# A change to a kernel

A Trainium2 kernel in raw Bass. Each change is traced through the code before it is run; then its result is given, and at the end why.

## The inputs

From the reference program:

~~~python
kernel_name = 'mk_flamingo_gated_d1_seqx_r4_dd8f09'
~~~

The reference program's inputs, by name, type and shape:

~~~text
x: float32 [8, 256, 256]
ctx_1024: float32 [8, 120, 256]
g_xattn: float32 [1]
g_ffn: float32 [1]
L0_xattn_Wq: float32 [256, 16, 16]
L0_xattn_Wk: float32 [256, 4, 16]
L0_xattn_Wv: float32 [256, 4, 16]
L0_xattn_Wo: float32 [16, 256]
L0_ffn_gate_w: float32 [8, 256]
L0_ffn_gate_up_proj: float32 [8, 2048, 256]
L0_ffn_down_proj: float32 [8, 256, 1024]
~~~

## The kernel

This version passes the check below. Parts that the changes do not touch are left out, as marked.

~~~python
from contextlib import ExitStack
import numpy as np
import concourse.bass as bass
from concourse import mybir
F32 = mybir.dt.float32
F32R = mybir.dt.float32r
BF16 = mybir.dt.bfloat16
I32 = mybir.dt.int32
U32 = mybir.dt.uint32
ALU = mybir.AluOpType
ACT = mybir.ActivationFunctionType
AX = mybir.AxisListType
P = 128
B, S, D = 8, 256, 256
A = 120
KVH, GROUPS, HD = 4, 4, 16
E, I = 8, 1024
T = B * S
NT = T // P
TB = S // P
KC = D // P
HR = 2 * HD
EPS = 1e-5
NBLK = (2 * T + E * (P - 1)) // P
NCOL = NBLK + 5
FULL = 2 * T // P
PAIRS = (FULL - 1) // 2
HALF = I // 2
JH = HALF // P
GU = KC * 2 * I
DN = (I // P) * D
RING = 4
CODES = 8 * (E - 2) + 7
PIECE = GU // 2
CHUNK = 512
assert DN == PIECE
CAP = T + P
SLOTS = E * CAP // P
META = E
XW = D + E + 2
RSTD, SHIFT = E, E + 1
KEEP = 16
HO = HD + 1
OW = KVH * HO
SETS = ((0, 1), (2, 3), (4, 5), (6,), (7,))
KEYS = ((0, 1), (1, 4), (4, 8))
SET_OF = {b: g for g, s in enumerate(SETS) for b in s}
ENDS = {s[-1]: g for g, s in enumerate(SETS)}
NS = len(SETS)
OT_AT = TB * OW
RANK_AT = KVH * A
KO = KVH * HD + E
INV_AT = D + E
PICKS = 2 * TB
DEPTH = 4
BY_POOL = 2
WOG_AT = 160
CONSTS = {}
def _const_columns():
    at = 0
    for name, n in (("ident", P), ("kcos", A), ("ksin", A), ("rope", S), ("before", P), ("prio", E),
                    ("base", E), ("limits", E * NT), ("earlier", E * E), ("blocks", NCOL),
                    ("first", E), ("alone", E), ("second", E), ("place", P), ("begin", SLOTS + 1), ("token", NT),
                    ("filler", 1)):
        CONSTS[name] = (at, at + n)
        at += n
    return at
NCONST = _const_columns()
NKV = 2 * KC * P + KC * KVH * HD + KC * E + 2
NWQ = KC * GROUPS * P
def build_program(nc, x_d, xT_d, ctx_d, kvw_d, wq_d, wo_d, woT_d, gu_d, dn_d, const_d, out_d):
    rows_d = nc.dram_tensor("rows_scratch", (T + P, XW), F32, kind="Internal").ap()
    ctx = ExitStack()
    with ctx:
        def sb(name, shape, dt=F32):
            return ctx.enter_context(nc.sbuf_tensor(name, shape, dt))
        def sem(name):
            return ctx.enter_context(nc.semaphore(name))
# ... lines 79 to 93 left out
        stats = sb("stats", [P, NT, 6])
        stats2 = sb("stats2", [P, NT, 6])
        mv = sb("mv", [P, NT, 2])
        mv2 = sb("mv2", [P, NT, 2])
        rs = sb("rs", [P, NT])
        vareps = sb("vareps", [P, 4, 2 * TB])
        mean_rstd = sb("mean_rstd", [P, 2, 2 * TB])
        expo = sb("expo", [P, 1])
        qrot = sb("qrot", [P, 2, S])
        negmax = sb("negmax", [P, TB, KVH])
        shift = sb("shift", [P, TB, KVH])
        rden = sb("rden", [P, TB, KVH])
        on = sb("on", [P, TB, KVH, HD])
        heads = sb("heads", [P, NWQ])
        raw_wq = heads[:, :].rearrange("p (c g n) -> p c g n", c=KC, g=GROUPS)
        wq = raw_wq[:, :, 0, :]
        probsT = heads[0:A, :].rearrange("a (h s) -> a h s", h=KVH)
        oT = sb("oT", [KO, S])
        tg = sb("tg", [P, 2])
        top = sb("top", [P, NT, E])
# ... lines 114 to 142 left out
        last_block = sb("last_block", [P, 1], I32)
        count_area = area[:, 0:E * NT]
        by_block = area[:, E * NT:E * NT + NCOL * E].rearrange("p (s e) -> p s e", e=E)
        by_base = area[:, E * NT + NCOL * E:E * NT + 2 * NCOL * E].rearrange("p (s e) -> p s e", e=E)
        by_piece = area[:, E * NT + 2 * NCOL * E:E * NT + 4 * NCOL * E].rearrange("p (n s e) -> p n s e", n=2, e=E)
        wraw = sb("wraw", [P, GU + DN])
        gu = sb("gu", [P, 2, 2, GU], F32R)
        dn = sb("dn", [P, 2, 2, DN], F32R)
        early = gu[:, 1, :, :].rearrange("p q n -> p (q n)").bitcast(F32)
        kbd = early[:, 0:B * KVH * A].rearrange("p (b h a) -> p b h a", b=B, h=KVH)
        krot = early[:, B * KVH * A:B * (KVH + 1) * A].rearrange("p (b a) -> p b a", b=B)
        probs = early[:, B * (KVH + 1) * A:(B * (KVH + 1) + 2 * TB * KVH) * A]\
            .rearrange("p (q j h a) -> p q j h a", q=2, j=TB, h=KVH)
        hits = dn[:, 1, :, :].rearrange("p q n -> p (q n)").bitcast(F32)
        at = DEPTH * PICKS * (SLOTS + 1)
        upto = hits[:, 0:at].rearrange("p (q i n) -> p q i n", q=DEPTH, i=PICKS)
        places = [hits[:, at + q * PICKS * P:at + (q + 1) * PICKS * P] for q in range(DEPTH - 1)]
        assert at + (DEPTH - 1) * PICKS * P <= 2 * DN
        at = E * NT + 2 * NCOL * E
        places.append(area[:, at:at + PICKS * P])
        at_place = [ap.rearrange("p (i n) -> p i n", i=PICKS) for ap in places]
# ... lines 164 to 167 left out
        at = 0
# ... lines 169 to 181 left out
        hT = sb("hT", [P, 2, 2, JH * P], F32R)
        misc = ctx.enter_context(nc.psum_tensor("misc", [P, 512], F32))
        qbank = ctx.enter_context(nc.psum_tensor("qbank", [P, 512], F32))
        sc = ctx.enter_context(nc.psum_tensor("sc", [P, TB, 512], F32))
        pT = ctx.enter_context(nc.psum_tensor("pT", [P, TB, 512], F32))
        att = ctx.enter_context(nc.psum_tensor("att", [P, TB, 512], F32))
        bank = [misc[:, :], qbank[:, :]] + [sc[:, i, :] for i in range(TB)] + [pT[:, i, :] for i in range(TB)] + [att[:, i, :] for i in range(TB)]
        o_ps = misc[:, 0:TB * OW].rearrange("p (j h d) -> p j h d", j=TB, h=KVH)
        oT_ps = misc[0:KO, OT_AT:OT_AT + S]
        def score_ps(j):
            return sc[:, j, 0:KVH * A].rearrange("p (h a) -> p h a", h=KVH)
        inv_ps = att[:, 0, INV_AT:INV_AT + SLOTS + 1]
        rank_ps = sc[:, 0, RANK_AT:RANK_AT + 4 * E].rearrange("p (t e) -> p t e", e=E)
        def c(name, n=P):
            a, b = CONSTS[name]
            return const[0:n, a:b]
        ident = c("ident")
        const_in, masks_in, wkv_in, wq_in, wo_in, woT_in = (
            sem(n) for n in ("const_in", "masks_in", "wkv_in", "wq_in", "wo_in", "woT_in"))
        ctx_in = [sem(f"ctx_in{g}") for g in range(3)]
# ... lines 202 to 206 left out
        k_psum, krot_ready, kbd_ready, v_psum, v_ready = (sem(n) for n in ("k_psum", "krot_ready", "kbd_ready", "v_psum", "v_ready"))
        moments1, moments2, rs_ready, rstd2_ready = (
            sem(n) for n in ("moments1", "moments2", "rs_ready", "rstd2_ready"))
        q_psum, qrot_ready, s_psum, shift_ready, exp_done = (
            sem(n) for n in ("q_psum", "qrot_ready", "s_psum", "shift_ready", "exp_done"))
# ... lines 212 to 233 left out
        def gu_part(where, part, col, n):
            flat = gu[:, :, :, :].rearrange("p s q n -> p (s q n)")
            return flat[:, bass.ds(where * (2 * GU) + (part * GU + col), n)]
        def dn_part(where, part, col, n):
            flat = dn[:, :, :, :].rearrange("p s q n -> p (s q n)")
            return flat[:, bass.ds(where * (2 * DN) + (part * DN + col), n)]
        def piece_of(where, part, p):
            return gu_part(where, part, p * PIECE, PIECE) if p < 2 else dn_part(where, part, 0, DN)
        def chunk_of(part, p, n):
            if p < 2:
                return gu[:, 0, part, p * PIECE + n * CHUNK:p * PIECE + (n + 1) * CHUNK]
            return dn[:, 0, part, n * CHUNK:(n + 1) * CHUNK]
        def tiles_of(g):
            return TB * SETS[g][0], TB * (SETS[g][-1] + 1)
        x_v = x_d[0:T, :].rearrange("(t p) d -> p t d", p=P)
        SPAN = 2 * S
        EARLY_CONST = CONSTS["before"][0]
        def load_xT(eng, g):
            eng.dma_start(xT_all[:, :, SPAN * g:SPAN * (g + 1)], xT_d[:, :, SPAN * g:SPAN * (g + 1)])\
               .then_inc(xT_in[g], 16)
        def load_x(eng, b):
            eng.dma_start(x[:, TB * b:TB * b + TB, :], x_v[:, TB * b:TB * b + TB, :]).then_inc(x_in[b], 16)
# ... lines 256 to 263 left out
            def load_piece(q):
                e, p = divmod(q, 3)
                if e >= 1:
                    sp.wait_ge(w_lo, q - 2)
                src = gu_d[e][:, p * PIECE:(p + 1) * PIECE] if p < 2 else dn_d[e]
                sp.dma_start(wraw[:, p * PIECE:(p + 1) * PIECE], src).then_inc(w_in[p], 16)
# ... lines 270 to 285 left out
            def store_rows(g):
                a, z = TB * SETS[g][0], TB * (SETS[g][-1] + 1)
                sp.wait_ge(row_ready, g + 1)
                sp.wait_ge(rstd2_ready, z)
                sp.dma_start(rows_v[:, a:z, :], x[:, a:z, :]).then_inc(rows_out, 16)
# ... lines 291 to 306 left out
        def _(pool):
# ... lines 308 to 310 left out
            nc.gpsimd.memset(v[:, :, :, :], 1.0).then_inc(fills, 1)
            nc.gpsimd.memset(kbd[:, 0:4, :, :], 0.0).then_inc(fills, 1)
            nc.gpsimd.memset(kbd[:, 4:8, :, :], 0.0).then_inc(fills, 1)
            pool.sem_inc(y_free, RING)
            pool.wait_ge(fills, 6)
            def split_low(e, p):
                pool.wait_ge(w_hi, 3 * e + (p + 1))
                where = e & 1
                nc.gpsimd.tensor_tensor(piece_of(where, 1, p), wraw[:, p * PIECE:(p + 1) * PIECE],
                                        piece_of(where, 0, p), ALU.subtract).then_inc(w_lo, 1)
            def split_low_first(p):
                pool.wait_ge(w_hi, p + 1)
                for n in range(PIECE // CHUNK):
                    nc.gpsimd.tensor_tensor(chunk_of(1, p, n), wraw[:, p * PIECE + n * CHUNK:p * PIECE + (n + 1) * CHUNK],
                                            chunk_of(0, p, n), ALU.subtract).then_inc(w_lo_first, 1)
            n_step = [0]
            def power(var, b, n, out, sig):
                tmp = vareps[:, n_step[0] % 4, 0:TB * n]
                n_step[0] += 1
                nc.gpsimd.tensor_scalar(tmp, var[:, TB * b:TB * (b + n), 1], EPS, None, ALU.add).then_inc(pool_step, 1)
                pool.wait_ge(pool_step, n_step[0])
                nc.gpsimd.tensor_tensor(out, tmp, expo[:, 0:1].broadcast_to([P, TB * n]), ALU.pow).then_inc(sig, n)
            def score_scale(b, n):
                pool.wait_ge(moments1, TB * (b + n))
                power(mv, b, n, rs[:, TB * b:TB * (b + n)], rs_ready)
            def second_norm(g):
                a, n = SETS[g][0], len(SETS[g])
                pool.wait_ge(moments2, TB * (a + n))
                rstd = x[:, TB * a:TB * (a + n), D + RSTD]
                power(mv2, a, n, rstd, rstd2_ready)
                pool.wait_ge(rstd2_ready, 2 * a + n)
                tmp = mean_rstd[:, g % 2, 0:TB * n]
                n_step[0] += 1
                nc.gpsimd.tensor_tensor(tmp, mv2[:, TB * a:TB * (a + n), 0], rstd, ALU.mult).then_inc(pool_step, 1)
                pool.wait_ge(pool_step, n_step[0])
                nc.gpsimd.tensor_scalar(x[:, TB * a:TB * (a + n), D + SHIFT], tmp, -1.0, None, ALU.mult)\
                  .then_inc(rstd2_ready, n)
            def share_out(g):
                a, z = tiles_of(g)
                n = z - a
                pool.wait_ge(chosen_ready, g + 1)
                pool.wait_ge(odds_ready, g + 1)
                n_step[0] += 1
                nc.gpsimd.tensor_tensor(wpart[:, 0:n, :, :], pick[:, a:z, :, :],
                                        odds[:, a:z, :].rearrange("p t (k o) -> p t k o", o=1).broadcast_to([P, n, 2, E]),
                                        ALU.mult).then_inc(pool_step, 1)
                pool.wait_ge(pool_step, n_step[0])
                nc.gpsimd.tensor_tensor(x[:, a:z, D:D + E], wpart[:, 0:n, 0, :], wpart[:, 0:n, 1, :], ALU.add)\
                  .then_inc(row_ready, 1)
            def place_values(g):
                a, z = tiles_of(g)
                pool.wait_ge(slot_ready, g + 1)
                nc.gpsimd.tensor_tensor(
                    value[:, a:z, :], c("token")[:, a:z].rearrange("p (t o) -> p t o", o=1).broadcast_to([P, z - a, 2]),
                    place[:, a:z, :], ALU.subtract).then_inc(value_ready, 1)
                pool.wait_ge(value_ready, g + 1)
            def mark_places(b, n):
                if b >= DEPTH:
                    pool.wait_ge(inverted, b - DEPTH + 1)
                for i in range(n):
                    t, k = TB * b + i // 2, i % 2
                    ins = nc.gpsimd.tensor_scalar(at_place[b % DEPTH][:, i, :], c("place"), place[:, t, k:k + 1],
                                                  value[:, t, k:k + 1], ALU.is_equal, ALU.mult)
                ins.then_inc(hits_ready, 1)
            score_scale(0, 1)
            score_scale(1, 1)
# ... lines 377 to 397 left out
            def column(s):
                return pool.value_load(tab[0:1, 4, bass.ds(s, 1)], min_val=0, max_val=SLOTS - 1)
            def keep_index(into, s, i):
                nc.gpsimd.tensor_copy(into[:, i:i + 1], token_at[:, bass.ds(column(s), 1)]).then_inc(index_kept, 1)
            def gather(s, q, index):
                if not isinstance(s, int) or s >= 2:
                    pool.wait_ge(x_staged, s - 1)
                    pool.wait_ge(weights_kept, s - 1)
                pool.sem_inc(index_settled, 1)
                nc.gpsimd.indirect_dma_start(out=xg[:, q, :], out_offset=None, in_=rows_d,
                                             in_offset=bass.IndirectOffsetOnAxis(ap=index, axis=0))                  .then_inc(x_loaded[q], 16)
            def scatter(n, r, index):
                pool.wait_ge(y_out, n + 1)
                pool.sem_inc(index_settled, 1)
                nc.gpsimd.indirect_dma_start(
                    out=out_d, out_offset=bass.IndirectOffsetOnAxis(ap=index, axis=0),
                    in_=y[:, r, :], in_offset=None, compute_op=ALU.add).then_inc(y_added, 16)
            def middle_piece(s):
                v = pool.value_load(tab[0:1, 1, bass.ds(s, 1)], min_val=0, max_val=CODES)
                with pool.If(v > 0):
                    split_low((v >> 3) + 1, 1)
            def end_pieces(s):
                v = pool.value_load(tab[0:1, 2, bass.ds(s, 1)], min_val=0, max_val=CODES)
                with pool.If(v > 0):
                    for p in range(3):
                        with pool.If((v & (1 << p)) > 0):
                            split_low((v >> 3) + 1, p)
            def step(s, r):
                middle_piece(s)
                pool.wait_ge(index_kept, s * 2 + 4)
                here, ahead = (r + 1) % RING, (r + 2) % RING
                scatter(s - 1, r, index_out[:, r:r + 1])
                gather(s + 4, here % 2, index_in[:, here:here + 1])
                keep_index(index_out, s, here)
                keep_index(index_in, s + 5, ahead)
                end_pieces(s)
                pool.wait_ge(y_added, 16 * s)
                pool.sem_inc(y_free, 1)
# ... lines 436 to 457 left out
            SURE = (FULL - 1) // RING
# ... lines 459 to 461 left out
            def steps_while_used(s, r, n):
                used = pool.value_load(tab[0:1, 3, bass.ds(s, 1)], min_val=0, max_val=1)
                with pool.If(used > 0):
                    step(s, r)
                    if n > 1:
                        steps_while_used(s + 1, (r + 1) % RING, n - 1)
            ROUNDS = (NBLK - 1) // RING
# ... lines 469 to 478 left out
        def _(act):
            def load_ctx(g):
                a, z = KEYS[g][0] * A, KEYS[g][1] * A
                act.dma_start(ctxT[:, :, a:z], ctx_d[:, :, a:z]).then_inc(ctx_in[g], 16)
# ... lines 483 to 490 left out
            def split_high(e, p):
                act.wait_ge(w_in[p], (e + 1) * 16)
                where = e & 1
                nc.scalar.activation(piece_of(where, 0, p), wraw[:, p * PIECE:(p + 1) * PIECE],
                                     ACT.Copy).then_inc(w_hi, 1)
            def exponentials(b, j):
                act.wait_ge(shift_ready, TB * b + j + 1)
                if b >= 2:
                    act.wait_ge(pT_psum, TB * (b - 2) + j + 1)
                t = TB * b + j
                for hh in range(KVH):
                    ins = nc.scalar.activation(probs[:, b % 2, j, hh, :], score_ps(j)[:, hh, :], ACT.Exp,
                                               bias=shift[:, j, hh:hh + 1], scale=rs[:, t:t + 1])
                ins.then_inc(exp_done, 1)
            def copy_pT(b, j):
                act.wait_ge(pT_psum, TB * b + j + 1)
                if b >= 1:
                    act.wait_ge(o_psum, b)
                nc.scalar.activation(probsT[:, :, P * j:P * (j + 1)], pT[0:A, j, :].rearrange("a (h s) -> a h s", h=KVH),
                                     ACT.Copy).then_inc(pT_copied, 1)
            def copy_v(n, b0, b1, src):
                act.wait_ge(v_psum, n)
                act.wait_ge(fills, 4)
                nc.scalar.activation(v[:, b0:b1, :, 0:HD].rearrange("a b h d -> a (b h) d"),
                                     src.rearrange("a (n d) -> a n d", d=HD), ACT.Copy).then_inc(v_ready, 1)
            def place_keys(g):
                b0, b1 = KEYS[g]
                act.wait_ge(krot_ready, g + 1)
                act.wait_ge(fills, 6)
                for hh in range(KVH):
                    rows = slice(HR * hh, HR * (hh + 1))
                    ins = nc.scalar.activation(kbd[rows, b0:b1, hh, :], krot[rows, b0:b1, :], ACT.Copy)
                ins.then_inc(kbd_ready, 1)
            def copy_oT(b):
                act.wait_ge(oT_psum, b + 1)
                if b >= 1:
                    act.wait_ge(att_psum, b)
                nc.scalar.activation(oT[:, :], oT_ps, ACT.Copy).then_inc(oT_ready, 1)
            def second_odds(g):
                act.wait_ge(gap_ready, g + 1)
                act.wait_ge(rstd2_ready, 2 * SETS[g][0] + len(SETS[g]))
                for t in range(TB * SETS[g][0], TB * (SETS[g][-1] + 1)):
                    ins = nc.scalar.activation(odds[:, t, :], gaps[:, t, :], ACT.Exp, scale=x[:, t, D + RSTD:D + RSTD + 1])
                ins.then_inc(odds_ready, 1)
            place_keys(0)
            exponentials(0, 0)
# ... lines 537 to 556 left out
            def stage(s, q):
                act.wait_ge(x_loaded[q], 16 * ((s >> 1) + 1))
                nc.scalar.activation(xs[:, :], xg[:, q, 0:D], ACT.Identity, scale=xg[:, q, D + RSTD:D + RSTD + 1],
                                     bias=xg[:, q, D + SHIFT:D + SHIFT + 1]).then_inc(x_staged, 1)
                nc.scalar.activation(meta[:, bass.ds((s & (KEEP - 1)) * META, META)], xg[:, q, D:D + META], ACT.Copy)\
                  .then_inc(weights_kept, 1)
            def x_high(s, par):
                act.wait_ge(xT_made, s + 1)
                nc.scalar.activation(xT[:, par, 0, :, :].rearrange("p c t -> p (c t)"), bank[7][:, 0:D],
                                     ACT.Copy).then_inc(xT_hi, 1)
            def gate(s, hf):
                act.wait_ge(gu_made, 2 * s + hf + 1)
                if not isinstance(s, int) or s >= 1:
                    act.wait_ge(h_made, 2 * s + hf - 1)
                nc.scalar.activation(silu[:, hf, :], bank[2 * hf][:, :], ACT.Silu).then_inc(silu_made, 1)
            def h_high(s, hf):
                act.wait_ge(hT_made, 2 * s + hf + 1)
                nc.scalar.activation(hT[:, hf, 0, :], bank[4 + hf][:, :], ACT.Copy).then_inc(hT_hi, 1)
            def middle_piece(s):
                v = act.value_load(tab[0:1, 1, bass.ds(s, 1)], min_val=0, max_val=CODES)
                with act.If(v > 0):
                    split_high((v >> 3) + 1, 1)
            def end_pieces(s):
                v = act.value_load(tab[0:1, 2, bass.ds(s, 1)], min_val=0, max_val=CODES)
                with act.If(v > 0):
                    if not isinstance(s, int) or s >= 1:
                        act.wait_ge(y_made, s)
                    for p in range(3):
                        with act.If((v & (1 << p)) > 0):
                            split_high((v >> 3) + 1, p)
            def step(s, par, first=False):
                gate(s, 0)
                if not first:
                    h_high(s - 1, 1)
                x_high(s + 1, 1 - par)
                stage(s + 2, par)
                if not first:
                    middle_piece(s)
                gate(s, 1)
                h_high(s, 0)
                end_pieces(s)
# ... lines 598 to 605 left out
            def steps_while_used(i, u):
                s = i * 4 + (FULL - 1 + u)
                used = act.value_load(tab[0:1, 3, bass.ds(s, 1)], min_val=0, max_val=1)
                with act.If(used > 0):
                    step(s, (FULL - 1 + u) % 2)
                    if u < 3:
                        steps_while_used(i, u + 1)
# ... lines 613 to 620 left out
        def _(pe):
            wka_v, wkb_v, wv_v, gw_v = (w.rearrange("p (c n) -> p c n", c=KC) for w in (wka, wkb, wv, gw))
            def project_keys(g, to_a, to_b):
                pe.wait_ge(ctx_in[g], 16)
                if g >= 1:
                    pe.wait_ge(krot_ready, g)
                a, z = KEYS[g][0] * A, KEYS[g][1] * A
                for to, w in ((to_a, wka_v), (to_b, wkb_v)):
                    for k in range(KC):
                        mm = nc.tensor.matmul(to[:, 0:z - a], w[:, k, :], ctxT[:, k, a:z],
                                              start=(k == 0), stop=(k == KC - 1))
                mm.then_inc(k_psum, 1)
            def project_values(b0, b1, to):
                for b in range(b0, b1):
                    for k in range(KC):
                        mm = nc.tensor.matmul(to[:, (b - b0) * 64:(b - b0 + 1) * 64], ctxT[:, k, b * A:(b + 1) * A],
                                              wv_v[:, k, :], start=(k == 0), stop=(k == KC - 1))
                mm.then_inc(v_psum, 1)
            def warm_up(n):
                for _ in range(n):
                    nc.tensor.matmul(qbank[:, 0:P], ones[:, :], ones[:, :], start=True, stop=True)
            def stay_warm(n):
                for _ in range(n):
                    nc.tensor.matmul(sc[:, 1, :], ident, const[:, 0:512], start=True, stop=True)
            def project_q(g):
                pe.wait_ge(xT_in[g], 16)
                if g >= 1:
                    pe.wait_ge(qrot_ready, 2 * g)
                for k in range(KC):
                    mm = nc.tensor.matmul(qbank[:, :], wqc[:, k, :], xT_all[:, k, SPAN * g:SPAN * (g + 1)],
                                          start=(k == 0), stop=(k == KC - 1))
                mm.then_inc(q_psum, 1)
            def scores(b, j):
                if j == 0:
                    pe.wait_ge(qrot_ready, b + 1)
                    pe.wait_ge(kbd_ready, 1 if b < KEYS[0][1] else 2 if b < KEYS[1][1] else 3)
                if b >= 1:
                    pe.wait_ge(exp_done, TB * (b - 1) + j + 1)
                nc.tensor.matmul(sc[:, j, 0:KVH * A], qrot[:, b % 2, P * j:P * (j + 1)],
                                 kbd[:, b, :, :].rearrange("p h a -> p (h a)"), start=True, stop=True).then_inc(s_psum, 1)
            def transpose_probs(b, j):
                pe.wait_ge(exp_done, TB * b + j + 1)
                if b >= 1:
                    pe.wait_ge(pT_copied, TB * (b - 1) + j + 1)
                for hh in range(KVH):
                    mm = nc.tensor.transpose(pT[0:A, j, P * hh:P * (hh + 1)], probs[:, b % 2, j, hh, :], ident)
                mm.then_inc(pT_psum, 1)
            def mix_values(b, j):
                if b >= 1:
                    pe.wait_ge(oT_ready, b)
                pe.wait_ge(pT_copied, TB * b + j + 1)
                for hh in range(KVH):
                    mm = nc.tensor.matmul(o_ps[:, j, hh, :], probsT[:, hh, P * j:P * (j + 1)], v[:, b, hh, :],
                                          start=True, stop=True)
                if j == TB - 1:
                    mm.then_inc(o_psum, 1)
            def transpose_o(b):
                pe.wait_ge(on_ready, b + 1)
                for k in range(KC):
                    nc.tensor.matmul(misc[KVH * HD:KO, OT_AT:OT_AT + S], gc[:, k, :], xT_all[:, k, S * b:S * (b + 1)],
                                     start=(k == 0), stop=(k == KC - 1))
                for j in range(TB):
                    mm = nc.tensor.transpose(misc[0:KVH * HD, OT_AT + P * j:OT_AT + P * (j + 1)],
                                             on[:, j, :, :].rearrange("p h d -> p (h d)"), ident)
                mm.then_inc(oT_psum, 1)
            def attend(b, j):
                pe.wait_ge(oT_ready, b + 1)
                if b == 0:
                    pe.wait_ge(krot_ready, 3)
                    pe.wait_ge(wo_ready, 2)
                else:
                    pe.wait_ge(x2_ready, b)
                mm = nc.tensor.matmul(att[:, j, 0:D + E], oT[:, P * j:P * (j + 1)], wo[:, :], start=True, stop=True)
                if j == TB - 1:
                    mm.then_inc(att_psum, 1)
            def ranks(g):
                a, z = TB * SETS[g][0], TB * (SETS[g][-1] + 1)
                n = z - a
                wide = n + (z == NT)
                if g >= 1:
                    pe.wait_ge(slot_ready, g)
                pe.wait_ge(exp_done, TB * min(SETS[g][-1] + 3, B) - 1)
                out = rank_ps[:, 0:wide, :].rearrange("p t e -> p (t e)")
                nc.tensor.matmul(out, ones_bf[:, :], base_bf[:, :, :].broadcast_to([P, wide, E]), start=True, stop=False)
                for t in range(a):
                    nc.tensor.matmul(out, ones_bf[:, :], chosen[:, t:t + 1, :].broadcast_to([P, wide, E]),
                                     start=False, stop=False)
                pe.wait_ge(chosen_ready, g + 1)
                for t in range(a, z):
                    later = a + wide - (t + 1)
                    if later:
                        nc.tensor.matmul(rank_ps[:, t + 1 - a:wide, :].rearrange("p t e -> p (t e)"), ones_bf[:, :],
                                         chosen[:, t:t + 1, :].broadcast_to([P, later, E]), start=False, stop=False)
                nc.tensor.matmul(out, before_bf[:, :], chosen[:, a:a + wide, :].rearrange("p t e -> p (t e)"),
                                 start=False, stop=True).then_inc(rank_psum, 1)
            def invert(b, first, last):
                pe.wait_ge(hits_ready, b + 1)
                if b == B - 1:
                    pe.wait_ge(last_hits, 1)
                pe.wait_ge(upto_ready, b + 1)
                for i in range(PICKS):
                    mm = nc.tensor.matmul(inv_ps, at_place[b % DEPTH][:, i, :], upto[:, b % DEPTH, i, :],
                                          start=(b == first and i == 0), stop=(b == last and i == PICKS - 1))
                mm.then_inc(inverted, 1)
            pe.wait_ge(fills, 4)
            warm_up(12)
# ... lines 727 to 731 left out
            for k in range(KC):
                mm = nc.tensor.matmul(misc[:, 0:P], ones[:, :], wq[:, k, :], start=(k == 0), stop=(k == KC - 1))
            mm.then_inc(col_psum, 1)
            pe.wait_ge(wq_ready, 1)
            project_q(0)
            pe.wait_ge(gc_ready, 1)
            pe.wait_ge(woT_in, 16)
            for k in range(KC):
                mm = nc.tensor.matmul(misc[0:KVH * HD, WOG_AT:WOG_AT + E], woT[:, k, :], gc[:, k, :],
                                      start=(k == 0), stop=(k == KC - 1))
            mm.then_inc(wog_psum, 1)
            scores(0, 0)
            scores(0, 1)
            project_keys(1, att[:, 0, :], att[:, 1, :])
            pe.wait_ge(ctx_in[2], 16)
            project_values(0, B, pT[0:A, 1, :])
            project_q(1)
            pe.wait_ge(const_in, 16)
            for t in range(B + 1):
                if t + 1 < B:
                    scores(t + 1, 0)
                if t < B:
                    transpose_probs(t, 0)
                if t + 1 < B:
                    scores(t + 1, 1)
                if t < B and t - 2 in ENDS:
                    ranks(ENDS[t - 2])
                if t >= 1:
                    transpose_o(t - 1)
                if t == B:
                    ranks(NS - 2)
                if t < B:
                    if t == 0:
                        pe.wait_ge(v_ready, 1)
# ... lines 766 to 788 left out
            def transpose_x(s):
                pe.wait_ge(x_staged, s + 1)
                if not isinstance(s, int) or s >= 1:
                    pe.wait_ge(xT_split, s)
                for k in range(KC):
                    mm = nc.tensor.transpose(bank[7][:, k * P:(k + 1) * P], xs[:, k * P:(k + 1) * P], ident)
                mm.then_inc(xT_made, 1)
            def expand(s, par, hf, e):
                if hf == 0:
# ... lines 798 to 802 left out
                for k in range(KC):
                    for xp, wp in ((0, 0), (0, 1), (1, 0)):
                        if hf == 0 and k == 0 and xp == 1:
                            pe.wait_ge(xT_split, s + 1)
                        for n, col in ((0, hf * HALF), (1, I + hf * HALF)):
                            mm = nc.tensor.matmul(bank[2 * hf + n][:, :], xT[:, par, xp, k, :],
                                                  gu_part(where, wp, k * 2 * I + col, HALF),
                                                  start=(k == 0 and xp == 0 and wp == 0), stop=(k == KC - 1 and xp == 1))
                mm.then_inc(gu_made, 1)
            def transpose_h(s, hf):
                pe.wait_ge(h_made, 2 * s + hf + 1)
                if not isinstance(s, int) or s >= 1:
                    pe.wait_ge(hT_split, 2 * s + hf - 1)
                for j in range(JH):
                    mm = nc.tensor.transpose(bank[4 + hf][:, j * P:(j + 1) * P], h[:, hf, j * P:(j + 1) * P], ident)
                mm.then_inc(hT_made, 1)
            def contract(s, hf, e):
                pe.wait_ge(hT_split, 2 * s + hf + 1)
# ... lines 821 to 829 left out
                if hf == 1:
                    mm.then_inc(y_made, 1)
            def expert_of(s):
                return pe.value_load(tab[0:1, 0, bass.ds(s, 1)], min_val=0, max_val=E - 1)
            def step(s, par, first=False):
                e = expert_of(s)
                expand(s, par, 0, e)
                if not first:
                    e_before = expert_of(s - 1)
                    transpose_h(s - 1, 1)
                    contract(s - 1, 0, e_before)
                transpose_x(s + 1)
                expand(s, par, 1, e)
                transpose_h(s, 0)
                if not first:
                    contract(s - 1, 1, e_before)
# ... lines 846 to 853 left out
            def steps_while_used(i, u):
                s = i * 4 + (FULL - 1 + u)
                used = pe.value_load(tab[0:1, 3, bass.ds(s, 1)], min_val=0, max_val=1)
                with pe.If(used > 0):
                    step(s, (FULL - 1 + u) % 2)
                    if u < 3:
                        steps_while_used(i, u + 1)
# ... lines 861 to 868 left out
        def _(dve):
            V = nc.vector
            n_step = [0]
            def link(ins):
                n_step[0] += 1
                ins.then_inc(dve_step, 1)
                dve.wait_ge(dve_step, n_step[0])
            def moments(b, of, into, sig):
                for t in range(TB * b, TB * b + TB):
                    V.bn_stats(of[:, t, :], x[:, t, 0:D]).then_inc(dve_step, 1)
                    n_step[0] += 1
                for t in range(TB * b, TB * b + TB):
                    dve.wait_ge(dve_step, n_step[0] - TB + 1 + t - TB * b)
                    V.bn_aggr(into[:, t, :], of[:, t, :]).then_inc(sig, 1)
            def first_moments(b):
                dve.wait_ge(x_in[b], 16)
                moments(b, stats, mv, moments1)
            def rope_keys(g):
                dve.wait_ge(k_psum, g + 1)
                b0, n = KEYS[g][0], KEYS[g][1] - KEYS[g][0]
                kr, tmp = krot[:, b0:b0 + n, :], ktmp[:, 0:n, :]
                both = lambda name: c(name).rearrange("p (o a) -> p o a", o=1).broadcast_to([P, n, A])
                by_batch = lambda j: att[:, j, 0:n * A].rearrange("p (b a) -> p b a", b=n)
                V.tensor_tensor(kr, by_batch(0), both("kcos"), ALU.mult).then_inc(dve_step, 1)
                V.tensor_tensor(tmp, by_batch(1), both("ksin"), ALU.mult).then_inc(dve_step, 1)
                n_step[0] += 2
                dve.wait_ge(dve_step, n_step[0])
                V.tensor_tensor(kr, kr, tmp, ALU.add).then_inc(krot_ready, 1)
            def rotate_q(b):
                if b % 2 == 0:
                    dve.wait_ge(q_psum, b // 2 + 1)
                if b >= 2:
                    dve.wait_ge(s_psum, TB * (b - 1))
                V.tensor_tensor(qrot[:, b % 2, :], qbank[:, S * (b % 2):S * (b % 2 + 1)], c("rope"), ALU.mult)\
                 .then_inc(qrot_ready, 1)
            def softmax_shift(b):
                dve.wait_ge(s_psum, TB * (b + 1))
                if b >= 1:
                    dve.wait_ge(exp_done, TB * b)
                link(V.tensor_reduce(negmax[:, :, :], sc[:, :, 0:KVH * A].rearrange("p j (h a) -> p j h a", h=KVH),
                                     AX.X, ALU.max, negate=True))
                dve.wait_ge(rs_ready, b + 1)
                V.tensor_tensor(shift[:, :, :], negmax[:, :, :],
                                rs[:, TB * b:TB * (b + 1)].rearrange("p (j o) -> p j o", o=1).broadcast_to([P, TB, KVH]),
                                ALU.mult).then_inc(shift_ready, TB)
            def normalise_o(b):
                dve.wait_ge(o_psum, b + 1)
                if b >= 1:
                    dve.wait_ge(oT_psum, b)
                link(V.reciprocal(rden[:, :, :], o_ps[:, :, :, HD]))
                V.tensor_tensor(on[:, :, :, :], o_ps[:, :, :, 0:HD],
                                rden[:, :, :].rearrange("p j (h o) -> p j h o", o=1).broadcast_to([P, TB, KVH, HD]),
                                ALU.mult).then_inc(on_ready, 1)
            def best_two(b):
                dve.wait_ge(att_psum, b + 1)
                for j in range(TB):
                    V.max(top[:, TB * b + j, :], att[:, j, D:D + E]).then_inc(dve_step, 1)
                    n_step[0] += 1
                dve.wait_ge(dve_step, n_step[0])
                V.tensor_tensor(ties[:, TB * b:TB * (b + 1), :, :],
                                att[:, :, D:D + E].rearrange("p j (k e) -> p j k e", k=1).broadcast_to([P, TB, 2, E]),
                                top[:, TB * b:TB * (b + 1), 0:2].rearrange("p j (k e) -> p j k e", e=1)
                                .broadcast_to([P, TB, 2, E]), ALU.is_equal).then_inc(top_done, 1)
            def choose(g):
                a, z = tiles_of(g)
                dve.wait_ge(top_done, SETS[g][-1] + 1)
                n = z - a
                both = ties[:, a:z, :, :]
                link(V.tensor_tensor(both, both, c("prio").rearrange("p (o q e) -> p o q e", o=1, q=1)
                                     .broadcast_to([P, n, 2, E]), ALU.mult))
                def first_of(k):
                    link(V.tensor_reduce(best[:, 0:n, 0], ties[:, a:z, k, :], AX.X, ALU.max))
                    link(V.tensor_tensor(pick[:, a:z, k, :], ties[:, a:z, k, :], best[:, 0:n, :].broadcast_to([P, n, E]),
                                         ALU.is_equal))
# ... lines 943 to 948 left out
            def add_residual(b):
                rows = x[:, TB * b:TB * b + TB, 0:D]
                V.tensor_tensor(rows, att[:, :, 0:D], rows, ALU.add).then_inc(x2_ready, 1)
            def second_moments(b):
                dve.wait_ge(x2_ready, b + 1)
                moments(b, stats2, mv2, moments2)
            def logit_gap(g):
                a, z = tiles_of(g)
                V.tensor_tensor(gaps[:, a:z, :], top[:, a:z, 0:2], top[:, a:z, 0:1].broadcast_to([P, z - a, 2]),
                                ALU.subtract).then_inc(gap_ready, 1)
            def ranks_of_picks(g):
                a, z = tiles_of(g)
                n = z - a
                dve.wait_ge(rank_psum, g + 1)
                link(V.tensor_tensor(prod[:, 0:n, :, :], pick[:, a:z, :, :],
                                     rank_ps[:, 0:n, :].rearrange("p t (o e) -> p t o e", o=1).broadcast_to([P, n, 2, E]),
                                     ALU.mult))
            def slots(g):
                a, z = tiles_of(g)
                n = z - a
                whole = lambda ap, i: ap[:, i, a:z, :].rearrange("p t k -> p (t k)")
                with nc.allow_low_precision(reason="whole numbers below 2 ** 24"):
                    link(V.tensor_reduce(whole(slot_i, 0), prod[:, 0:n, :, :].rearrange("p t k e -> p (t k) e"),
                                         AX.X, ALU.add))
                link(V.tensor_scalar(whole(slot_i, 1), whole(slot_i, 0), P - 1, None, ALU.bitwise_and))
                V.tensor_copy(slot_f[:, :, a:z, :], slot_i[:, :, a:z, :]).then_inc(slot_ready, 1)
            def mark_slots(b):
                dve.wait_ge(slot_ready, SET_OF[b] + 1)
                if b >= DEPTH:
                    dve.wait_ge(inverted, b - DEPTH + 1)
                V.tensor_tensor(upto[:, b % DEPTH, :, :],
                                c("begin").rearrange("p (o n) -> p o n", o=1).broadcast_to([P, PICKS, SLOTS + 1]),
                                slot[:, TB * b:TB * (b + 1), :].rearrange("p t (k o) -> p (t k) o", o=1)
                                .broadcast_to([P, PICKS, SLOTS + 1]), ALU.is_le).then_inc(upto_ready, 1)
            def mark_last_places():
                b = B - 1
                dve.wait_ge(value_ready, NS)
                for i in range(BY_POOL, PICKS):
                    t, k = TB * b + i // 2, i % 2
                    ins = V.tensor_scalar(at_place[b % DEPTH][:, i, :], c("place"), place[:, t, k:k + 1],
                                          value[:, t, k:k + 1], ALU.is_equal, ALU.mult)
                ins.then_inc(last_hits, 1)
            def add_places(g):
                dve.wait_ge(inverted, SETS[g][-1] + 1)
                if g == 0:
                    link(V.tensor_copy(from_begin, inv_ps))
                else:
                    link(V.tensor_tensor(from_begin, inv_ps, from_begin, ALU.add))
            def find_tokens():
                add_places(NS - 1)
                V.scalar_tensor_tensor(out=token_at[:, :], in0=from_begin[:, 0:SLOTS], scalar=c("filler"),
                                       in1=from_begin[:, 1:SLOTS + 1], op0=ALU.add, op1=ALU.subtract).then_inc(token_at_ready, 1)
            def x_low(s, par):
                dve.wait_ge(xT_hi, s + 1)
                V.tensor_tensor(xT[:, par, 1, :, :].rearrange("p c t -> p (c t)"), bank[7][:, 0:D],
                                xT[:, par, 0, :, :].rearrange("p c t -> p (c t)"), ALU.subtract).then_inc(xT_split, 1)
# ... lines 1005 to 1010 left out
            for k in range(KC):
                ins = V.scalar_tensor_tensor(out=wqc[:, k, :], in0=misc[:, 0:P], scalar=-1.0 / D, in1=wq[:, k, :],
                                             op0=ALU.mult, op1=ALU.add)
                if k < KC - 1:
                    ins.then_inc(dve_step, 1)
                    n_step[0] += 1
                else:
                    dve.wait_ge(dve_step, n_step[0])
                    ins.then_inc(wq_ready, 1)
            for k in range(KC):
                ins = V.scalar_tensor_tensor(out=gc[:, k, :], in0=misc[:, P:P + E], scalar=-1.0 / D,
                                             in1=gw[:, k * E:(k + 1) * E], op0=ALU.mult, op1=ALU.add)
                if k < KC - 1:
                    ins.then_inc(dve_step, 1)
                    n_step[0] += 1
                else:
                    dve.wait_ge(dve_step, n_step[0])
                    ins.then_inc(gc_ready, 1)
            dve.wait_ge(const_in, 16)
            rope_keys(0)
# ... lines 1031 to 1040 left out
            V.tensor_scalar(wo[0:KVH * HD, D:D + E], misc[0:KVH * HD, WOG_AT:WOG_AT + E], tg[0:KVH * HD, 0:1], None,
                            ALU.mult).then_inc(wo_ready, 1)
            rope_keys(1)
            first_moments(1)
# ... lines 1045 to 1059 left out
                    link(V.tensor_copy(before_bf[:, :], c("before")))
# ... lines 1061 to 1093 left out
            link(V.tensor_tensor(cum, c("earlier").rearrange("p (e n) -> p e n", e=E),
                                 nblk[:, :].rearrange("p (o e) -> p o e", o=1).broadcast_to([P, E, E]), ALU.mult))
# ... lines 1096 to 1106 left out
            link(V.tensor_scalar(tabf[:, 0, :], c("blocks"), endblk[:, E - 1:E], None, ALU.is_lt))
            V.tensor_tensor(tab[:, 4, :], tabf[:, 3, :], tabf[:, 0, :], ALU.mult).then_inc(bases_ready, 1)
            link(V.tensor_copy(tab[:, 3, :], tabf[:, 0, :]))
            link(V.tensor_reduce(tabf[:, 0, :], by_block, AX.X, ALU.add))
# ... lines 1111 to 1129 left out
            def product(s, hf):
                dve.wait_ge(silu_made, 2 * s + hf + 1)
                if not isinstance(s, int) or s >= 1:
                    dve.wait_ge(hT_made, 2 * s + hf - 1)
                V.tensor_tensor(h[:, hf, :], silu[:, hf, :], bank[2 * hf + 1][:, :], ALU.mult).then_inc(h_made, 1)
            def h_low(s, hf):
                dve.wait_ge(hT_hi, 2 * s + hf + 1)
                V.tensor_tensor(hT[:, hf, 1, :], bank[4 + hf][:, :], hT[:, hf, 0, :], ALU.subtract)\
                 .then_inc(hT_split, 1)
            def weigh(s, last=False):
# ... lines 1140 to 1147 left out
                V.tensor_scalar(scale, meta[:, bass.ds((s & (KEEP - 1)) * META + e, 1)], den[:, 0:1], tg[:, 1:2],
                                ALU.mult, ALU.mult).then_inc(weight_made, 1)
                dve.wait_ge(weight_made, s + 1)
                dve.wait_ge(y_made, s + 1)
# ... lines 1152 to 1155 left out
                out = y[:, 0, :] if last else y[:, :, :].rearrange("p r d -> p (r d)")[:, bass.ds((s & (RING - 1)) * D, D)]
                V.tensor_scalar(out, bank[6][:, 0:D], scale, None, ALU.mult).then_inc(y_out, 1)
            def step(s, par, first=False):
                product(s, 0)
                if not first:
                    h_low(s - 1, 1)
                x_low(s + 1, 1 - par)
                product(s, 1)
                h_low(s, 0)
                if not first:
                    weigh(s - 1)
# ... lines 1167 to 1170 left out
            def steps_while_used(i, u):
                s = i * 4 + (FULL - 1 + u)
                used = dve.value_load(tab[0:1, 3, bass.ds(s, 1)], min_val=0, max_val=1)
                with dve.If(used > 0):
                    step(s, (FULL - 1 + u) % 2)
                    if u < 3:
                        steps_while_used(i, u + 1)
# ... lines 1178 to 1184 left out
    def put(name, value):
        a, b = CONSTS[name]
        out[:, a:b] = value
# ... lines 1188 to 1214 left out
def kernel(**inputs):
# ... lines 1216 to 1225 left out
    def by_chunk(a):
        return a.reshape(KC, P, -1).transpose(1, 0, 2).reshape(P, -1)
# ... lines 1228 to 1233 left out
    rows = np.zeros((T + P, XW), np.float32)
    rows[:T, :D] = x
    rows[T:, D] = 1
    arrays = {
# ... lines 1238 to 1242 left out
        "wo": np.block([[np.tile(Wo, (KVH, 1)), np.zeros((KVH * HD, E), np.float32)],
                        [np.zeros((E, D), np.float32), np.eye(E, dtype=np.float32)]]),
        "woT": by_chunk(np.tile(Wo.T, (1, KVH))).reshape(P, KC, KVH * HD),
# ... lines 1246 to 1251 left out
    aps = [nc.dram_tensor(f"in_{k}", a.shape, mybir.dt.from_np(a.dtype), kind="ExternalInput").ap() for k, a in arrays.items()]
    out = nc.dram_tensor("out", (T + P, D), F32, kind="ExternalOutput").ap()
# ... lines 1254 to 1257 left out
~~~

## The check

Each version is built for the chip and then run in the instruction-level simulator with its race detector on. The run must end, and the outputs must be finite and agree with the reference within bounds. A version can fail by a data race, a semaphore race, a deadlock, NaN or inf, wrong values, a read of memory that it has not written, or a refusal by the build. The simulator fills memory that was never written with NaN and refuses most reads of bytes that still belong to an earlier tile.

## Change 1, to the kernel above

~~~diff
--- before.py
+++ after.py
@@ -47,6 +47,7 @@
 SET_OF = {b: g for g, s in enumerate(SETS) for b in s}
 ENDS = {s[-1]: g for g, s in enumerate(SETS)}
 NS = len(SETS)
+PAIR = KVH // 2
 OT_AT = TB * OW
 RANK_AT = KVH * A
 KO = KVH * HD + E
@@ -100,8 +101,8 @@
         mean_rstd = sb("mean_rstd", [P, 2, 2 * TB])
         expo = sb("expo", [P, 1])
         qrot = sb("qrot", [P, 2, S])
-        negmax = sb("negmax", [P, TB, KVH])
-        shift = sb("shift", [P, TB, KVH])
+        negmax = sb("negmax", [P, PAIR, TB, PAIR])
+        shift = sb("shift", [P, PAIR, TB, PAIR])
         rden = sb("rden", [P, TB, KVH])
         on = sb("on", [P, TB, KVH, HD])
         heads = sb("heads", [P, NWQ])
@@ -149,9 +150,9 @@
         gu = sb("gu", [P, 2, 2, GU], F32R)
         dn = sb("dn", [P, 2, 2, DN], F32R)
         early = gu[:, 1, :, :].rearrange("p q n -> p (q n)").bitcast(F32)
-        kbd = early[:, 0:B * KVH * A].rearrange("p (b h a) -> p b h a", b=B, h=KVH)
-        krot = early[:, B * KVH * A:B * (KVH + 1) * A].rearrange("p (b a) -> p b a", b=B)
-        probs = early[:, B * (KVH + 1) * A:(B * (KVH + 1) + 2 * TB * KVH) * A]\
+        kbd = early[:, 0:B * PAIR * A].rearrange("p (b h a) -> p b h a", b=B, h=PAIR)
+        krot = early[:, B * PAIR * A:B * (PAIR + 1) * A].rearrange("p (b a) -> p b a", b=B)
+        probs = early[:, B * (PAIR + 1) * A:(B * (PAIR + 1) + 2 * TB * KVH) * A]\
             .rearrange("p (q j h a) -> p q j h a", q=2, j=TB, h=KVH)
         hits = dn[:, 1, :, :].rearrange("p q n -> p (q n)").bitcast(F32)
         at = DEPTH * PICKS * (SLOTS + 1)
@@ -188,8 +189,9 @@
         bank = [misc[:, :], qbank[:, :]] + [sc[:, i, :] for i in range(TB)] + [pT[:, i, :] for i in range(TB)] + [att[:, i, :] for i in range(TB)]
         o_ps = misc[:, 0:TB * OW].rearrange("p (j h d) -> p j h d", j=TB, h=KVH)
         oT_ps = misc[0:KO, OT_AT:OT_AT + S]
-        def score_ps(j):
-            return sc[:, j, 0:KVH * A].rearrange("p (h a) -> p h a", h=KVH)
+        def score_ps(j, hh):
+            at = (PAIR * j + hh % PAIR) * A
+            return sc[:, hh // PAIR, at:at + A]
         inv_ps = att[:, 0, INV_AT:INV_AT + SLOTS + 1]
         rank_ps = sc[:, 0, RANK_AT:RANK_AT + 4 * E].rearrange("p (t e) -> p t e", e=E)
         def c(name, n=P):
@@ -499,8 +501,8 @@
                     act.wait_ge(pT_psum, TB * (b - 2) + j + 1)
                 t = TB * b + j
                 for hh in range(KVH):
-                    ins = nc.scalar.activation(probs[:, b % 2, j, hh, :], score_ps(j)[:, hh, :], ACT.Exp,
-                                               bias=shift[:, j, hh:hh + 1], scale=rs[:, t:t + 1])
+                    ins = nc.scalar.activation(probs[:, b % 2, j, hh, :], score_ps(j, hh), ACT.Exp,
+                                               bias=shift[:, hh // PAIR, j, hh % PAIR:hh % PAIR + 1], scale=rs[:, t:t + 1])
                 ins.then_inc(exp_done, 1)
             def copy_pT(b, j):
                 act.wait_ge(pT_psum, TB * b + j + 1)
@@ -519,7 +521,7 @@
                 act.wait_ge(fills, 6)
                 for hh in range(KVH):
                     rows = slice(HR * hh, HR * (hh + 1))
-                    ins = nc.scalar.activation(kbd[rows, b0:b1, hh, :], krot[rows, b0:b1, :], ACT.Copy)
+                    ins = nc.scalar.activation(kbd[rows, b0:b1, hh % PAIR, :], krot[rows, b0:b1, :], ACT.Copy)
                 ins.then_inc(kbd_ready, 1)
             def copy_oT(b):
                 act.wait_ge(oT_psum, b + 1)
@@ -650,14 +652,17 @@
                     mm = nc.tensor.matmul(qbank[:, :], wqc[:, k, :], xT_all[:, k, SPAN * g:SPAN * (g + 1)],
                                           start=(k == 0), stop=(k == KC - 1))
                 mm.then_inc(q_psum, 1)
-            def scores(b, j):
-                if j == 0:
-                    pe.wait_ge(qrot_ready, b + 1)
-                    pe.wait_ge(kbd_ready, 1 if b < KEYS[0][1] else 2 if b < KEYS[1][1] else 3)
+            def scores(b):
+                pe.wait_ge(qrot_ready, b + 1)
+                pe.wait_ge(kbd_ready, 1 if b < KEYS[0][1] else 2 if b < KEYS[1][1] else 3)
                 if b >= 1:
-                    pe.wait_ge(exp_done, TB * (b - 1) + j + 1)
-                nc.tensor.matmul(sc[:, j, 0:KVH * A], qrot[:, b % 2, P * j:P * (j + 1)],
-                                 kbd[:, b, :, :].rearrange("p h a -> p (h a)"), start=True, stop=True).then_inc(s_psum, 1)
+                    pe.wait_ge(exp_done, TB * b)
+                for j in range(TB):
+                    for q in range(PAIR):
+                        rows = slice(HR * PAIR * q, HR * PAIR * (q + 1))
+                        mm = nc.tensor.matmul(sc[:, q, PAIR * A * j:PAIR * A * (j + 1)], qrot[rows, b % 2, P * j:P * (j + 1)],
+                                              kbd[rows, b, :, :].rearrange("p h a -> p (h a)"), start=True, stop=True)
+                mm.then_inc(s_psum, 1)
             def transpose_probs(b, j):
                 pe.wait_ge(exp_done, TB * b + j + 1)
                 if b >= 1:
@@ -740,20 +745,17 @@
                 mm = nc.tensor.matmul(misc[0:KVH * HD, WOG_AT:WOG_AT + E], woT[:, k, :], gc[:, k, :],
                                       start=(k == 0), stop=(k == KC - 1))
             mm.then_inc(wog_psum, 1)
-            scores(0, 0)
-            scores(0, 1)
+            scores(0)
             project_keys(1, att[:, 0, :], att[:, 1, :])
             pe.wait_ge(ctx_in[2], 16)
             project_values(0, B, pT[0:A, 1, :])
             project_q(1)
             pe.wait_ge(const_in, 16)
             for t in range(B + 1):
-                if t + 1 < B:
-                    scores(t + 1, 0)
                 if t < B:
                     transpose_probs(t, 0)
                 if t + 1 < B:
-                    scores(t + 1, 1)
+                    scores(t + 1)
                 if t < B and t - 2 in ENDS:
                     ranks(ENDS[t - 2])
                 if t >= 1:
@@ -898,19 +900,20 @@
                 if b % 2 == 0:
                     dve.wait_ge(q_psum, b // 2 + 1)
                 if b >= 2:
-                    dve.wait_ge(s_psum, TB * (b - 1))
+                    dve.wait_ge(s_psum, b - 1)
                 V.tensor_tensor(qrot[:, b % 2, :], qbank[:, S * (b % 2):S * (b % 2 + 1)], c("rope"), ALU.mult)\
                  .then_inc(qrot_ready, 1)
             def softmax_shift(b):
-                dve.wait_ge(s_psum, TB * (b + 1))
+                dve.wait_ge(s_psum, b + 1)
                 if b >= 1:
                     dve.wait_ge(exp_done, TB * b)
-                link(V.tensor_reduce(negmax[:, :, :], sc[:, :, 0:KVH * A].rearrange("p j (h a) -> p j h a", h=KVH),
+                link(V.tensor_reduce(negmax[:, :, :, :].rearrange("p q j h -> p q (j h)"),
+                                     sc[:, :, 0:KVH * A].rearrange("p q (n a) -> p q n a", a=A),
                                      AX.X, ALU.max, negate=True))
                 dve.wait_ge(rs_ready, b + 1)
-                V.tensor_tensor(shift[:, :, :], negmax[:, :, :],
-                                rs[:, TB * b:TB * (b + 1)].rearrange("p (j o) -> p j o", o=1).broadcast_to([P, TB, KVH]),
-                                ALU.mult).then_inc(shift_ready, TB)
+                V.tensor_tensor(shift[:, :, :, :], negmax[:, :, :, :],
+                                rs[:, TB * b:TB * (b + 1)].rearrange("p (q j h) -> p q j h", q=1, h=1)
+                                .broadcast_to([P, PAIR, TB, PAIR]), ALU.mult).then_inc(shift_ready, TB)
             def normalise_o(b):
                 dve.wait_ge(o_psum, b + 1)
                 if b >= 1:
~~~

### Trace

1. Hunks in order.
 - `PAIR = 2` is added.
 - `negmax` and `shift` become [P, 2, 2, 2] in the order pair, j, head in pair; still 8 words a partition.
 - `kbd` in `early` shrinks to 2 head slots a batch; `krot` and `probs` move down.
 - `score_ps(j, hh)` picks bank `hh // 2`, columns `(2j + hh % 2) * 120`.
 - `exponentials` uses the new score and bias views.
 - `place_keys` writes slot `hh % PAIR`.
 - `scores(b)` does both j at once, four matmuls on 64 rows each, one increment of `s_psum`.
 - The PE main sequence calls `scores(0)`, then `scores(t + 1)` after `transpose_probs(t, 0)`.
 - `rotate_q` and `softmax_shift` wait for new `s_psum` counts; the reduction and the product get new views.

2. Layout of `early`: 2*GU = 8192 words. `kbd` is 8*2*120 = 1920 words (0 to 1919), `krot` 960 (1920 to 2879), `probs` 1920 (2880 to 4799). The three are disjoint and in bounds. The memsets `kbd[:, 0:4, :, :]` and `kbd[:, 4:8, :, :]` cover words 0 to 1919, so every `kbd` word is zeroed before `place_keys`, which waits for `fills` 6. No NaN gap opens.

3. Does the move expose `probs` to expert weights? Flat words 0 to 4095 of `gu[:, 1]` are the high part and 4096 to 8191 the low part. `probs` lay at 4800 to 6719, wholly in the low part; now 2880 to 4095 lies in the high part's piece 1, written by ACT in `split_high`. For expert 1 the printed calls are `split_high((v >> 3) + 1, ...)` with v read from `tab`, inside the expert steps. ACT is a strict FIFO, and the printed `copy_pT` waits `pT_psum` up to `TB * b + j + 1` = 16 for batch 7, after which PE has read all `probs`. Routing tables can exist only after every batch has been attended. Pool's `split_low` waits `w_hi`. The order survives; the left-out ACT lines are not needed unless they split expert 1 sooner, which nothing printed shows.

4. Block structure. Head hh occupies rows 32hh to 32hh+31. Rows 0 to 63 hold head 0 in slot 0 and head 1 in slot 1, zeros elsewhere; rows 64 to 127 hold heads 2 and 3. With q = 0, `kbd[0:64, b]` against `qrot[0:64]` gives heads 0 and 1, 240 columns; q = 1 gives heads 2 and 3. Contraction within each 64 rows drops only terms that were zero. Values agree with the former 480-column product.

5. Where they land: `sc[:, q, 240*j : 240*(j+1)]`. For j=1, head 3: bank 1, columns (2+1)*120 = 360 to 479. `score_ps(1, 3)`: bank 3//2 = 1, at = (2*1+1)*120 = 360. For j=0, head 2: bank 1, column 0; same in both. All columns stay below 480, so `rank_ps` at 480 to 511 of bank 0 keeps its bytes.

6. Could the two row tiles collide? The Trainium skill's PSUM page says TensorE writes from different row tiles must not share a bank at the same time. Row tile 0 always goes to `sc[:, 0]` and row tile 64 always to `sc[:, 1]`, so the two that may run together never share one. The j=1 matmul of a row tile shares its bank only with the same row tile. Row starts 0 and 64 are legal; output is 240 columns, within 512. Each has `start=True, stop=True`; the second start clears bits, not the data of j=0. Nothing accumulates across them.

7. Is one increment on the last matmul enough? The TensorE page says matmuls start and complete in program order, row tiles included, so (j=1, q=1) finishing covers the other three.

8. Counts of `s_psum`: after `scores(b)` it is b+1. `softmax_shift(b)` waits b+1: 1 for b=0, 5 for b=4, 8 for b=7. `rotate_q(b)` waits b-1, meaning `scores(b-2)` is done, the last reader of `qrot[:, b % 2]`: for b=2 the wait is 1, for b=7 it is 6. Both match.

9. Overwriting scores: `scores(b)` waits `exp_done` 2b, both exponentials of b-1. This is required, since each j now reads both banks. `shift` is rewritten only after `softmax_shift` waits `exp_done` 2b, as before.

10. Deadlock? At t=0 `transpose_probs(0, 0)` waits `exp_done` 1, then `scores(1)` waits 2. `exponentials(0, 1)` needs only `shift_ready` 2, given by one increment of TB. At t=4: `exponentials(4, 1)` needs `pT_psum` 2*2+2 = 6, from the transposes of batch 2. `scores(5)` waits 10 at the place where `scores(5, 1)` waited 10. The removed early `scores(t+1, 0)` alone released nobody, since `softmax_shift` needed both. At t=7 no scores are issued. No cycle appears.

11. Views: the reduction input is [P, 2, 4, 120] with n = 2j + head, the output [P, 2, (j h)] = [P, 2, 4], the same order. `rs` becomes [P, 1, 2, 1] broadcast to [P, 2, 2, 2], varying with j only; correct. The bias `shift[:, hh//2, j, hh%2 : hh%2+1]` is [P, 1]. Three free dimensions match the shape `best_two` uses. At most one PSUM input for each DVE instruction; SBUF starts are all partition 0.

12. Rank matmuls in bank 0: does `ranks` now meet ACT there? `ranks(2)` at t=7 waits `exp_done` 2*8-1 = 15, so `exponentials(7, 1)` may still be running. Formerly it read only bank 1; now heads 0 and 1 come from bank 0, columns 240 to 479. PE writes columns 480 to 511 of that bank. Bytes are disjoint but the bank × quadrants are shared, and the PSUM page calls that a collision on the chip.

13. Does that fail this check? In the passing kernel `ranks(0)` at t=3 follows `scores(4, 1)` with a wait of 7 only; its first matmul writes bank 0 while `softmax_shift(4)`, released by `s_psum` 10, reads bank 0. No semaphore orders that pair either, and that version passes. The detector therefore does not reject every unordered pair sharing a bank with disjoint bytes. The new pair is of the same kind. A check of actual overlap in time could still catch it, which leaves real risk.

14. Weighing: layout, values, counts and order close. The riskiest new access is the read of bank 0 by `exponentials(7, 1)` beside `ranks(2)`; the bytes are kept apart by `RANK_AT = KVH * A`. The overwriting hazard closes at `pe.wait_ge(exp_done, TB * b)`. The expected result is a pass, with a bank conflict as the alternative.

Verdict before the run: it passes the check (chance of passing: 72 in 100).

### Result

The version failed with a data race.

~~~text
PsumBankConflict: PSUM bank conflict (core 0): PE WRITE(sc) and the earlier Activation READ(sc) both use PSUM bank 2, partitions 0-31, and nothing orders them: the earlier instruction is Activation instruction #113 and engine PE is only synchronized with Activation instructions through #111.
Prior Instruction I-3024 : ACT Activation out=[dt.float32@gu_set+12632:[[16384, 128], [1, 120]]] in=[dt.float32@sc_set+360:[[1024, 128], [1, 120]], dt.float32@shift_set+3:[[8, 128], [1, 1]], dt.float32@rs_set+15:[[16, 128], [1, 1]], 0] func=ActivationFunctionType.Exp 
Current Instruction I-4764 :  PE Matmult wait:S[exp_done]>=15 out=[dt.float32@sc_set+480:[[1024, 128], [1, 32]]] in=[dt.bfloat16@base_bf_set:[[8, 128], [0, 4], [1, 8]], dt.bfloat16@ones_bf_set:[[128, 128], [1, 128]]] start_tensor_calc=True stop_tensor_calc=False tile_size=(128, 128) tile_position=(0, 0) 
~~~

## Trying a fix

Step 12 found it: I-3024 is `exponentials(7, 1)` for head 1, reading `sc` at 360; I-4764 is the first matmul of `ranks(2)`, writing at 480. Its wait of 15 covers Activation #111, not #113. The threshold must include both j of the batch.

~~~diff
--- before.py
+++ after.py
@@ -705,5 +705,5 @@
                 if g >= 1:
                     pe.wait_ge(slot_ready, g)
-                pe.wait_ge(exp_done, TB * min(SETS[g][-1] + 3, B) - 1)
+                pe.wait_ge(exp_done, TB * min(SETS[g][-1] + 3, B))
                 out = rank_ps[:, 0:wide, :].rearrange("p t e -> p (t e)")
                 nc.tensor.matmul(out, ones_bf[:, :], base_bf[:, :, :].broadcast_to([P, wide, E]), start=True, stop=False)
~~~

The waits become 8, 12 and 16 for the first three sets. `scores(4)` and `scores(6)` already wait for 8 and 12; only 16 is new. `exponentials(7, 1)` needs `shift_ready` 16, given together with 15, and `pT_psum` 12, reached at t=5. Activation #111 and #113 leave no room for a copy between the two exponentials, so a deadlock is unlikely. Left-out DVE order and `stay_warm` calls are the remaining risk. Chance of passing: 87 in 100.

The patched version passed the check.

The run confirms that a wait for 16 orders `ranks(2)` after `exponentials(7, 1)` and does not deadlock; the patched version was not run on a chip. The patch cures the fault. That `pT_psum` 12 is "reached at t=5" was a guess at left-out lines, since no printed line calls `transpose_probs(t, 1)`. No other printed place needs mending.

## Why change 1 failed

The rule comes from the Trainium skill's PSUM page: two engines in one bank and quadrant collide even on disjoint columns. Before the change j = 1 read only `sc[:, 1]`, so the "- 1" was enough for `rank_ps` in `sc[:, 0]`. On a chip, overlap would raise the collision error and could corrupt the reads; not run there.

The trace in hindsight. Step 12 found the very pair, and the PSUM page it cites already settled it. Step 13 dismissed it with "The detector therefore does not reject every unordered pair sharing a bank with disjoint bytes". That inferred a tolerance of the checker from `softmax_shift(4)` and `ranks(0)`, whose order depends on the DVE call sequence, which is not printed; "No semaphore orders that pair either" was thus unproved.

Step 13 also passed over the PE waits in front of the ranks. `scores(4)` makes PE wait for 8 before `ranks(0)`, and `scores(4, 1)` of the passing kernel waits for 8 too, so "a wait of 7 only" holds for the wait inside `ranks(0)` but not for what PE had already waited for. At t = 7 the guard `if t + 1 < B` removes that cover, leaving 15 against the 16 needed; the patched version supplies it. Step 14's "the bytes are kept apart" closes nothing, since the conflict is by bank and quadrant. The counts in steps 8 to 10 hold on recounting.

To carry over. When a change moves which PSUM bank an engine's accesses fall in, recount every wait that guards another engine's accesses to the same bank and quadrant, at the last trip too, where a neighbouring wait may no longer be issued; disjoint columns do not order anything.
